# Batched transformer block: sixteen-head attention, normalisations and a ternary-weight feed-forward

A Trainium2 kernel in raw Bass, and a series of changes to it. Each change is traced through the code, then its result is given.

Every engine runs the same sequence of turns: turn i prepares batch i+2, attends to batch i, post-processes batch i-1 and finishes batch i-2, in 32 steps `s` on every engine but SP. The first and last turns are unrolled, and the middle ones run in a hardware loop whose counts come from a register. PSUM is used whole: four banks for `scoresT`, two for `scores`, one for `sums` and one for `misc`, which many small matmuls and transposes share through `take_misc`. Scores are built from bf16 parts of q and k, with the negated row maximum added as extra rows before `ACT.Exp`. Results are announced by counted semaphores, and `wait` turns a batch index into the count that must be reached.

## The inputs

The reference program's inputs, by name, type and shape:

~~~text
L0_attn_embedded: float32 [16, 512, 128]
L0_attn_Wq: float32 [128, 128]
L0_attn_bq: float32 [128]
L0_attn_Wk: float32 [128, 128]
L0_attn_bk: float32 [128]
L0_attn_Wv: float32 [128, 128]
L0_attn_bv: float32 [128]
L0_attn_gamma: float32 [128]
L0_attn_beta: float32 [128]
L0_ffn_w_up: float32 [512, 128]
L0_ffn_w_down: float32 [128, 512]
~~~

## The kernel

This version passes the check below. Parts that the changes do not touch are left out, as marked.

~~~python
from contextlib import ExitStack
import numpy as np
import concourse.bass as bass
from concourse import mybir
F32 = mybir.dt.float32
BF16 = mybir.dt.bfloat16
ALU = mybir.AluOpType
ACT = mybir.ActivationFunctionType
AX_X = mybir.AxisListType.X
P = 128
B, S, D = 16, 512, 128
H, HD = 16, 8
FF = 512
T = S // P
FT = FF // P
PAIRS = H // 2
QUADS = H // 4
UNITS = PAIRS * T
STEPS = QUADS * T
LEAD = 24
LAG = 4
RING = 8
Q_PART = (0, 0, 1, 1, 0, 2)
K_PART = (0, 1, 0, 1, 2, 0)
ROWS = len(Q_PART) * HD
ROWS_M = ROWS + 2
INV_SQRT_S = float(1.0 / np.float32(np.sqrt(S)))
LN_EPS = 1e-5
RMS_EPS = 1e-8
DMA = 16
class Turn:
    def __init__(self, offset, reg=None):
        self.offset, self.reg = offset, reg
    def plus(self, n):
        return Turn(self.offset + n, self.reg)
    @property
    def buf(self):
        return self.offset % 2
    @property
    def index(self):
        return self.offset if self.reg is None else self.reg * 2 + self.offset
    def count(self, per, n):
        c = per * self.offset + n
        return c if self.reg is None else self.reg * (2 * per) + c
def wait(eng, sem, turn, per, n, then=None):
    c = turn.count(per, n)
    if turn.reg is None and c < 1:
        return
    eng.wait_ge(sem, c)
    if then is not None and turn.reg is not None:
        eng.sem_inc(then, 1)
def build(nc, x, wq, bq, wk, bk, wv, bv, gamma, beta, w_up, w_down, out):
    with ExitStack() as ctx:
        def sb(name, shape, dt=F32):
            return ctx.enter_context(nc.sbuf_tensor(name, shape, dt))
        def sem(name):
            return ctx.enter_context(nc.semaphore(name))
        scoresT = [ctx.enter_context(nc.psum_tensor(f"scoresT{n}", [P, 2, S], F32)) for n in range(2)]
        scores = [ctx.enter_context(nc.psum_tensor(f"scores{n}", [P, S], F32)) for n in range(2)]
        sums = ctx.enter_context(nc.psum_tensor("sums", [P, S], F32))
        misc = ctx.enter_context(nc.psum_tensor("misc", [P, S], F32))
        sums_q = sums[:, :].rearrange("p (r a) -> p a r", a=S // 32)
        misc_t = misc[:, :].rearrange("p (t c) -> p t c", t=T)
        xn_dram = nc.dram_tensor("xn_dram", [B, S, D], F32).ap()
        part_dram = nc.dram_tensor("part_dram", [2, H, ROWS, S], BF16).ap()
        shift_dram = nc.dram_tensor("shift_dram", [2, 2, H // 2, S], BF16).ap()
        ident = sb("ident", [P, P])
        ident16 = sb("ident16", [P, P], BF16)
        ones = sb("ones", [P, P])
        exponents = sb("exponents", [P, 3, T])
        w_nat = sb("w_nat", [P, 3, D])
        wT = sb("wT", [P, 3, D])
        bias = sb("bias", [P, 2])
        bv_b = sb("bv_b", [P, D])
        gamma_b = sb("gamma_b", [P, D])
        beta_b = sb("beta_b", [P, D])
        ff_nat = sb("ff_nat", [P, 2, FF])
        ff_abs = sb("ff_abs", [P, 2, 2])
        ff_pos = sb("ff_pos", [P, FF])
        ff_neg = sb("ff_neg", [P, FF])
# ... lines 81 to 87 left out
        valid_v = sb("valid_v", [P, T])
        xn = sb("xn", [P, T, D])
        xs = sb("xs", [P, T, D])
        xs_neg = sb("xs_neg", [P, T, D])
        xnT = sb("xnT", [P, S])
        qk = sb("qk", [P, 2, S])
        parts = sb("parts", [P, 3, 2, S], BF16)
        v_tok = sb("v_tok", [P, T, D])
        q_rows = [sb(f"q_rows{n}", [P, PAIRS, S], BF16) for n in range(2)]
        k_rows = [sb(f"k_rows{n}", [P, PAIRS, S], BF16) for n in range(2)]
        v_one = [sb(f"v_one{n}", [P, T, QUADS, 4, 32]) for n in range(2)]
        v_only = [sb(f"v_only{n}", [P, T, QUADS, 4, 32]) for n in range(2)]
        one_only = [sb(f"one_only{n}", [P, T, 2, 32]) for n in range(2)]
        neg_max = sb("neg_max", [P, H, T])
        shift = [sb(f"shift{g}", [P, 2, H // 2, T], BF16) for g in range(2)]
        shiftT = [sb(f"shiftT{g}", [2 * (H // 2) * T, P], BF16) for g in range(2)]
        probs = [sb(f"probs{n}", [P, 2, S]) for n in range(RING)]
        diag = [sb(f"diag{n}", [P, 2, P]) for n in range(RING)]
        sums_sb = [sb(f"sums_sb{g}", [P, S // 32, 32]) for g in range(2)]
        sums_t = [sb(f"sums_t{g}", [P, S // 32, 2, 16]) for g in range(2)]
        x_res = sb("x_res", [P, T, D])
        xn_res = sb("xn_res", [P, T, D])
        inv_den = sb("inv_den", [P, S // 32, 2])
        z = sb("z", [P, T, D])
        z_neg = sb("z_neg", [P, T, D])
        x1 = sb("x1", [P, T, D])
        a_out = sb("a_out", [P, T, D])
        b_out = sb("b_out", [P, T, D])
        y = sb("y", [P, T, D])
        xr = sb("xr", [P, T, D])
        stat = {n: sb(f"stat_{n}", [P, T, 6]) for n in "abcd"}
        mv = {n: sb(f"mv_{n}", [P, T, 2]) for n in "abcd"}
        rs = {n: sb(f"rs_{n}", [P, 4, T]) for n in "abc"}
        xrT = sb("xrT", [P, S])
        up_sb = sb("up_sb", [P, FT, S])
        hT = sb("hT", [P, FT, S])
        h2 = sb("h2", [P, FT, S])
        ssq = sb("ssq", [P, T])
        rs_d = sb("rs_d", [P, 6, T])
        t_sb = sb("t_sb", [P, T, D])
        o_sb = sb("o_sb", [P, T, D])
        names = """weights_in ff_in consts_set ident_set ident_made w_transposed w_copied abs_done abs_summed
            thr_done pos_done neg_done tern_done diff_done ternary_done ffT_done ffT_copied rows_cleared""".split()
        names += """x_loaded stat1_done mv1_done eps1_done rs1_done xn_done mr_done valid_done xneg_done xs_done
            xn_stored xnT_ready xnT_copied q_ready q_copied k_ready k_copied v_ready v_added v_done
            hi_done mid_left mid_done low_done parts_stored rows_loaded v_placed""".split()
        names += """scoresT_ready exp_done masked summed sums_copied scores_ready max_done
            shift_hi shift_lo shift_ready shift_copied shift_stored shift_loaded""".split()
        names += """res_loaded sumsT_done inv_done z_scaled zneg_done z_done x1_done
            stata mva epsa rsa norma gam_done beta_done statb mvb epsb rsb normb y_done
            statc mvc epsc powc mulc addc invc rsc xr_done xrT_ready xrT_copied up_ready up_copied gelu_done
            h2_done ssq_ready ssq_copied msq_done rmsh_done rmsh_eps invh_done sqh_done
            t_ready t_copied statd mvd vard_done epsd powd rsd normd o_done stored""".split()
        sm = {n: sem("s_" + n) for n in names}
        setup = sm["rows_cleared"]
        def to_rows(src, n):
            return src.rearrange("(o n) -> o n", o=1).broadcast_to([P, n])
        block = ctx.enter_context(nc.Block())
        def turns(eng, body):
            for i in range(-2, 3):
                body(Turn(i))
            with eng.Fori(1, (B - 4) // 2) as k:
                for u in (1, 2):
                    body(Turn(u, k))
            for i in range(B - 3, B + 2):
                body(Turn(i))
        def has(turn, what):
            if turn.reg is not None:
                return True
            i = turn.offset
            return {"attend": 0 <= i < B, "ahead": 0 <= i + 1 < B, "prepare": 0 <= i + 2 < B,
                    "post": 0 <= i - 1 < B, "finish": 0 <= i - 2 < B}[what]
        def units_of_max(turn, s):
            u = s + LEAD
            if u < UNITS:
                return (turn, u) if has(turn, "attend") else None
            return (turn.plus(1), u - UNITS) if has(turn, "ahead") else None
        def step_of(turn, s):
            w = (s - LAG) // 2
            if s % 2:
                return None
            if w < 0:
                return (turn.plus(-1), w + STEPS) if has(turn, "post") else None
            return (turn, w) if has(turn, "attend") else None
        @block.sync
        def _(sp):
# ... lines 174 to 179 left out
            sp.dma_start(ff_nat[:, 0, :].rearrange("p (t d) -> p t d", t=FT),
                         w_up.rearrange("(t p) d -> p t d", p=P)).then_inc(sm["ff_in"], DMA)
            sp.dma_start(ff_nat[:, 1, :], w_down).then_inc(sm["ff_in"], DMA)
            def shift_out(b, g):
                wait(sp, sm["shift_copied"], b, 2, g + 1, setup)
                wait(sp, sm["shift_loaded"], b, 4 * DMA, 2 * DMA * (g - 1), setup)
                sp.dma_start(shift_dram[g].rearrange("c h (t q) -> (c h t) q", t=T),
                             shiftT[g][:, :]).then_inc(sm["shift_stored"], DMA)
                wait(sp, sm["shift_stored"], b, 2 * DMA, DMA * (g + 1), setup)
                for hp in range(2):
                    sp.dma_start(q_rows[b.buf][64 * hp + ROWS:64 * hp + ROWS_M, 4 * g:4 * g + 4, :],
                                 shift_dram[g].rearrange("c (r hp) q -> hp c r q", hp=2)[hp]
                                 ).then_inc(sm["shift_loaded"], DMA)
            def body(i):
                post, fin, prep = i.plus(-1), i.plus(-2), i.plus(2)
                if has(i, "prepare"):
                    wait(sp, sm["xn_done"], prep, 1, 0, setup)
                    sp.dma_start(x_in[:, :, :], x[prep.index].rearrange("(t p) d -> p t d", p=P)
                                 ).then_inc(sm["x_loaded"], DMA)
                if has(i, "post"):
                    wait(sp, sm["y_done"], post, 1, 0, setup)
                    wait(sp, sm["xn_stored"], post, DMA, DMA, setup)
                    sp.dma_start(x_res[:, :, :], x[post.index].rearrange("(t p) d -> p t d", p=P)
                                 ).then_inc(sm["res_loaded"], DMA)
                    sp.dma_start(xn_res[:, :, :], xn_dram[post.index].rearrange("(t p) d -> p t d", p=P)
                                 ).then_inc(sm["res_loaded"], DMA)
                if has(i, "finish"):
                    wait(sp, sm["o_done"], fin, 1, 1, setup)
                    sp.dma_start(out[fin.index].rearrange("(t p) d -> p t d", p=P),
                                 o_sb[:, :, :]).then_inc(sm["stored"], DMA)
                if has(i, "prepare"):
                    wait(sp, sm["xn_done"], prep, 1, 1, setup)
                    sp.dma_start(xn_dram[prep.index].rearrange("(t p) d -> p t d", p=P),
                                 xn[:, :, :]).then_inc(sm["xn_stored"], DMA)
                if has(i, "attend"):
                    shift_out(i, 1)
                if has(i, "prepare"):
                    wait(sp, sm["rows_loaded"], prep, 4 * DMA, 0, setup)
                    for which, part_of in ((0, Q_PART), (1, K_PART)):
                        wait(sp, sm["low_done"], prep, 2, which + 1, setup)
                        for slot, part in enumerate(part_of):
                            sp.dma_start(part_dram[which, :, HD * slot:HD * slot + HD, :],
                                         parts[:, part, which, :]).then_inc(sm["parts_stored"], DMA)
                if has(i, "ahead"):
                    shift_out(i.plus(1), 0)
                if has(i, "prepare"):
                    wait(sp, sm["parts_stored"], prep, 12 * DMA, 12 * DMA, setup)
                    wait(sp, sm["scoresT_ready"], i, UNITS, UNITS, setup)
                    if prep.reg is None and prep.offset < 2:
                        sp.wait_ge(sm["rows_cleared"], 1)
                    for which, rows in ((0, q_rows), (1, k_rows)):
                        for hp in range(2):
                            sp.dma_start(rows[prep.buf][64 * hp:64 * hp + ROWS, :, :],
                                         part_dram[which].rearrange("(r hp) k q -> hp k r q", hp=2)[hp]
                                         ).then_inc(sm["rows_loaded"], DMA)
# ... lines 235 to 238 left out
        def _(pe):
            reads = []
            def take_misc(reader):
                if reads:
                    wait(pe, *reads[-1])
                reads.append(reader)
            pe.wait_ge(sm["weights_in"], 8 * DMA)
            pe.wait_ge(sm["ident_made"], 2)
            for n in range(3):
                last = nc.tensor.transpose(misc[:, n * P:(n + 1) * P], w_nat[:, n, :], ident[:, :])
            last.then_inc(sm["w_transposed"], 1)
            pe.wait_ge(sm["consts_set"], 1)
            pe.wait_ge(sm["abs_done"], 1)
            nc.tensor.matmul(sums[:, 0:2], ones[:, :], ff_abs[:, 0, :], start=True, stop=True
                             ).then_inc(sm["abs_summed"], 1)
            pe.wait_ge(sm["ternary_done"], 2)
            for n in range(2):
                for t in range(FT):
                    last = nc.tensor.transpose(scoresT[0][:, n, t * P:(t + 1) * P],
                                               ff_nat[:, n, t * P:(t + 1) * P], ident[:, :])
            last.then_inc(sm["ffT_done"], 1)
            pe.wait_ge(sm["ffT_copied"], 1)
            pe.wait_ge(sm["w_copied"], 1)
            def score_unit(b, s):
                pair, kt = 2 * (s // 8) + s % 2, (s // 2) % T
                if s % 16 == 0:
                    wait(pe, sm["shift_loaded"], b, 4 * DMA, 2 * DMA * (s // 16 + 1))
                wait(pe, sm["exp_done"], b, UNITS, s - 1)
                for hp in range(2):
                    r = slice(64 * hp, 64 * hp + ROWS_M)
                    last = nc.tensor.matmul(scoresT[s % 2][:, hp, :], k_rows[b.buf][r, pair, kt * P:(kt + 1) * P],
                                            q_rows[b.buf][r, pair, :], start=True, stop=True)
                last.then_inc(sm["scoresT_ready"], 1)
            def max_unit(b, u):
                pair, qt = u // T, u % T
                if u == 0:
                    wait(pe, sm["rows_loaded"], b, 4 * DMA, 4 * DMA)
                for hp in range(2):
                    r = slice(64 * hp, 64 * hp + ROWS)
                    wait(pe, sm["max_done"], b, 2 * UNITS, 2 * u - 1 + hp)
                    nc.tensor.matmul(scores[hp][:, :], q_rows[b.buf][r, pair, qt * P:(qt + 1) * P],
                                     k_rows[b.buf][r, pair, :], start=True, stop=True
                                     ).then_inc(sm["scores_ready"], 1)
            def sum_step(b, w):
                quad, kt = w // T, w % T
                i, g = quad % 2, quad // 2
                if w == 0:
                    wait(pe, sm["v_placed"], b, 1, 1)
                if i == 0 and kt == 0:
                    wait(pe, sm["sums_copied"], b, 2, g)
                wait(pe, sm["masked"], b, UNITS, 2 * w + 2)
                n = (2 * w) % RING
                first, final = i == 0 and kt == 0, i == 1 and kt == T - 1
                for j in range(4):
                    nc.tensor.matmul(sums[32 * j:32 * j + 32, kt * P:], one_only[b.buf][:, kt, i, :],
                                     probs[n + j // 2][:, j % 2, kt * P:], start=first, stop=False)
                if kt:
                    for j in range(4):
                        nc.tensor.matmul(sums[32 * j:32 * j + 32, 0:kt * P], v_one[b.buf][:, kt, quad, j, :],
                                         probs[n + j // 2][:, j % 2, 0:kt * P], start=False, stop=False)
                for j in range(4):
                    last = nc.tensor.matmul(sums[32 * j:32 * j + 32, kt * P:(kt + 1) * P],
                                            v_only[b.buf][:, kt, quad, j, :], diag[n + j // 2][:, j % 2, :],
                                            start=False, stop=final)
                last.then_inc(sm["summed"], 1)
            def transpose4(src, ready):
                for t in range(T):
                    last = nc.tensor.transpose(misc_t[:, t, :], src(t), ident[:, :])
                last.then_inc(sm[ready], 1)
            def shift_transpose(b, g):
                take_misc((sm["shift_copied"], b, 2, g + 1))
                wait(pe, sm["shift_lo"], b, 2, g + 1, setup)
                nc.tensor.transpose(misc[0:64, 0:64].bitcast(BF16), shift[g][:, :, :, :].rearrange(
                    "p c h t -> p (c h t)"), ident16[:, :]).then_inc(sm["shift_ready"], 1)
            def body(i):
                post, prep = i.plus(-1), i.plus(2)
                reads.clear()
                if has(i.plus(-1), "post"):
                    reads.append((sm["t_copied"], i.plus(-2), 1, 1))
                elif has(i.plus(-1), "ahead"):
                    reads.append((sm["shift_copied"], i, 2, 1))
                for s in range(UNITS):
                    if has(i, "attend"):
                        score_unit(i, s)
                    if units_of_max(i, s):
                        max_unit(*units_of_max(i, s))
                    if step_of(i, s):
                        sum_step(*step_of(i, s))
                    if has(i, "post"):
                        if s == 14:
                            take_misc((sm["xrT_copied"], post, 1, 1))
                            wait(pe, sm["xr_done"], post, 1, 1)
                            transpose4(lambda t: xr[:, t, :], "xrT_ready")
                        if 15 <= s < 15 + FT:
                            f = s - 15
                            take_misc((sm["up_copied"], post, FT, f + 1))
                            if f == 0:
                                wait(pe, sm["xrT_copied"], post, 1, 1)
                            nc.tensor.matmul(misc[:, :], upT[:, f * P:(f + 1) * P], xrT[:, :],
                                             start=True, stop=True).then_inc(sm["up_ready"], 1)
                        if s == 26:
                            take_misc((sm["ssq_copied"], post, 1, 1))
                            wait(pe, sm["h2_done"], post, FT, FT)
                            for t in range(T):
                                for f in range(FT):
                                    last = nc.tensor.matmul(misc[:, t:t + 1], h2[:, f, t * P:(t + 1) * P],
                                                            ones[:, 0:1], start=f == 0, stop=f == FT - 1)
                            last.then_inc(sm["ssq_ready"], 1)
                        if 27 <= s < 27 + T:
                            t = s - 27
                            if t == 0:
                                take_misc((sm["t_copied"], post, 1, 1))
                                wait(pe, sm["gelu_done"], post, 1, 1)
                            for f in range(FT):
                                last = nc.tensor.matmul(misc_t[:, t, :], hT[:, f, t * P:(t + 1) * P],
# ... lines 354 to 356 left out
                    if has(i, "prepare"):
                        if s == 6:
                            take_misc((sm["xnT_copied"], prep, 1, 1))
                            wait(pe, sm["xs_done"], prep, 1, 1)
                            transpose4(lambda t: xs[:, t, :], "xnT_ready")
                        if s == 7:
                            take_misc((sm["q_copied"], prep, 1, 1))
                            wait(pe, sm["xnT_copied"], prep, 1, 1)
                            nc.tensor.matmul(misc[:, :], wT[:, 0, :], xnT[:, :], start=True, stop=True
                                             ).then_inc(sm["q_ready"], 1)
# ... lines 367 to 382 left out
        def _(act):
            act.wait_ge(sm["w_transposed"], 1)
            nc.scalar.copy(wT[:, :, :], misc[:, 0:3 * P].rearrange("p (n d) -> p n d", n=3)
                           ).then_inc(sm["w_copied"], 1)
            act.wait_ge(sm["ffT_done"], 1)
            nc.scalar.copy(upT[:, :], scoresT[0][:, 0, :])
            nc.scalar.copy(downT[:, :, :], scoresT[0][:, 1, :].rearrange("p (t d) -> p t d", t=FT)
                           ).then_inc(sm["ffT_copied"], 1)
            def body(i):
                post, prep = i.plus(-1), i.plus(2)
                for s in range(UNITS):
                    if has(i, "attend"):
                        wait(act, sm["scoresT_ready"], i, UNITS, s + 1)
                        wait(act, sm["summed"], i, STEPS, s // 2 - RING // 2 + 1)
                        nc.scalar.activation(probs[s % RING][:, :, :], scoresT[s % 2][:, :, :], ACT.Exp,
                                             scale=INV_SQRT_S).then_inc(sm["exp_done"], 1)
                    if s == 18 and has(i, "attend"):
                        wait(act, sm["summed"], i, STEPS, STEPS // 2)
                        wait(act, sm["sumsT_done"], i, 2, 0)
                        nc.scalar.copy(sums_sb[0][:, :, :], sums_q).then_inc(sm["sums_copied"], 1)
                    if has(i, "post"):
                        if s == 2:
                            wait(act, sm["summed"], post, STEPS, STEPS)
                            wait(act, sm["sumsT_done"], post, 2, 0)
                            nc.scalar.copy(sums_sb[1][:, :, :], sums_q).then_inc(sm["sums_copied"], 1)
                        if s == 14:
                            wait(act, sm["xrT_ready"], post, 1, 1)
                            wait(act, sm["up_ready"], post, FT, 0)
                            nc.scalar.copy(xrT[:, :], misc[:, :]).then_inc(sm["xrT_copied"], 1)
                        if 15 <= s < 15 + FT:
                            f = s - 15
                            wait(act, sm["up_ready"], post, FT, f + 1)
                            wait(act, sm["gelu_done"], post, 1, 0)
                            nc.scalar.copy(up_sb[:, f, :], misc[:, :]).then_inc(sm["up_copied"], 1)
                        if s == 18:
                            wait(act, sm["up_copied"], post, FT, FT)
                            wait(act, sm["t_ready"], post, 1, 0)
                            wait(act, sm["h2_done"], post, FT, 0)
                            nc.scalar.activation(hT[:, :, :], up_sb[:, :, :], ACT.Gelu
                                                 ).then_inc(sm["gelu_done"], 1)
                        if s == 30:
                            wait(act, sm["t_ready"], post, 1, 1)
                            wait(act, sm["normd"], post, 1, 0)
                            nc.scalar.copy(t_sb[:, :, :], misc_t).then_inc(sm["t_copied"], 1)
                    if has(i, "prepare"):
                        if s == 6:
                            wait(act, sm["xnT_ready"], prep, 1, 1)
                            wait(act, sm["v_ready"], prep, 1, 0)
                            nc.scalar.copy(xnT[:, :], misc[:, :]).then_inc(sm["xnT_copied"], 1)
                        for at, which, n in ((7, "q", 0), (8, "k", 1)):
                            if s == at:
                                wait(act, sm[which + "_ready"], prep, 1, 1)
                                wait(act, sm["low_done"], prep, 2, n - 1)
                                nc.scalar.activation(qk[:, n, :], misc[:, :], ACT.Identity, bias=bias[:, n:n + 1],
                                                     scale=1.0).then_inc(sm[which + "_copied"], 1)
                    for at, g, b, part in ((9, 1, i, "attend"), (24, 0, i.plus(1), "ahead")):
                        if s == at and has(i, part):
                            wait(act, sm["shift_ready"], b, 2, g + 1)
                            wait(act, sm["shift_stored"], b, 2 * DMA, DMA * (g - 1))
                            nc.scalar.copy(shiftT[g][:, :], misc[0:64, 0:64].bitcast(BF16)
                                           ).then_inc(sm["shift_copied"], 1)
            turns(act, body)
        @block.vector
        def _(dve):
# ... lines 447 to 452 left out
            nc.vector.tensor_scalar(ff_abs[:, 1, :], sums[:, 0:2], 1.0 / (FF * D), 0.5, ALU.mult, ALU.mult
                                    ).then_inc(sm["thr_done"], 1)
            dve.wait_ge(sm["thr_done"], 1)
            nc.vector.tensor_scalar(ff_abs[:, 0, :], ff_abs[:, 1, :], -1.0, None, ALU.mult
                                    ).then_inc(sm["thr_done"], 1)
            dve.wait_ge(sm["thr_done"], 2)
            for n in range(2):
                nc.vector.tensor_scalar(ff_pos[:, :], ff_nat[:, n, :], ff_abs[:, 1, n:n + 1], None, ALU.is_gt
                                        ).then_inc(sm["pos_done"], 1)
                nc.vector.tensor_scalar(ff_neg[:, :], ff_nat[:, n, :], ff_abs[:, 0, n:n + 1], None, ALU.is_lt
                                        ).then_inc(sm["neg_done"], 1)
                dve.wait_ge(sm["neg_done"], n + 1)
                nc.vector.tensor_tensor(ff_pos[:, :], ff_pos[:, :], ff_neg[:, :], ALU.subtract
                                        ).then_inc(sm["tern_done"], 1)
                dve.wait_ge(sm["tern_done"], n + 1)
                nc.vector.tensor_tensor(ff_neg[:, :], ff_pos[:, :], ff_nat[:, n, :], ALU.subtract
                                        ).then_inc(sm["diff_done"], 1)
                dve.wait_ge(sm["diff_done"], n + 1)
                nc.vector.tensor_tensor(ff_nat[:, n, :], ff_nat[:, n, :], ff_neg[:, :], ALU.add
                                        ).then_inc(sm["ternary_done"], 1)
                dve.wait_ge(sm["ternary_done"], n + 1)
            def statistics(b, src, st, mv_, st_sem, mv_sem):
                for t in range(T):
                    last = nc.vector.bn_stats(st[:, t, :], src[:, t, :])
                last.then_inc(sm[st_sem], 1)
                wait(dve, sm[st_sem], b, 1, 1, setup)
                for t in range(T):
                    last = nc.vector.bn_aggr(mv_[:, t, :], st[:, t, :])
                last.then_inc(sm[mv_sem], 1)
            def normalise(dst, src, mv_, scale, done):
                for t in range(T):
                    last = nc.vector.tensor_scalar(dst[:, t, :], src[:, t, :], mv_[:, t, 0:1], scale[:, t:t + 1],
                                                   ALU.subtract, ALU.mult)
                last.then_inc(sm[done], 1)
            def split_shift(b, g):
                wait(dve, sm["max_done"], b, 2 * UNITS, UNITS * (g + 1))
                wait(dve, sm["shift_ready"], b, 2, g - 1)
                nc.vector.tensor_copy(shift[g][:, 0], neg_max[:, 8 * g:8 * g + 8, :]).then_inc(sm["shift_hi"], 1)
                wait(dve, sm["shift_hi"], b, 2, g + 1)
                nc.vector.tensor_tensor(shift[g][:, 1], neg_max[:, 8 * g:8 * g + 8, :], shift[g][:, 0],
                                        ALU.subtract).then_inc(sm["shift_lo"], 1)
                wait(dve, sm["shift_lo"], b, 2, g + 1)
            def body(i):
                post, fin, prep = i.plus(-1), i.plus(-2), i.plus(2)
                for s in range(UNITS):
                    if units_of_max(i, s):
                        b, u = units_of_max(i, s)
                        for hp in range(2):
                            wait(dve, sm["scores_ready"], b, 2 * UNITS, 2 * u + hp + 1)
                            nc.vector.tensor_reduce(neg_max[:, 2 * (u // T) + hp, u % T:u % T + 1], scores[hp][:, :],
                                                    AX_X, ALU.max, negate=True).then_inc(sm["max_done"], 1)
                        if u % (UNITS // 2) == UNITS // 2 - 1:
                            split_shift(b, u // (UNITS // 2))
                    if has(i, "finish"):
                        if s == 1:
                            wait(dve, sm["rsd"], fin, 1, 1)
                            normalise(t_sb, t_sb, mv["d"], rs_d[:, 5, :], "normd")
                        if s == 2:
                            wait(dve, sm["normd"], fin, 1, 1)
                            wait(dve, sm["stored"], fin, DMA, 0)
                            nc.vector.tensor_tensor(o_sb[:, :, :], t_sb[:, :, :], y[:, :, :], ALU.add
                                                    ).then_inc(sm["o_done"], 1)
                    if has(i, "post"):
                        if s in (0, 4):
                            g = s // 4
                            wait(dve, sm["sums_copied"], post, 2, g + 1)
                            wait(dve, sm["x1_done"], post, 1, 0)
                            nc.vector.transpose(sums_t[g][:, :, :, :].rearrange("p a i c -> p (a i c)"),
                                                sums_sb[g][:, :, :].rearrange("p a r -> p (a r)")
                                                ).then_inc(sm["sumsT_done"], 1)
                            wait(dve, sm["sumsT_done"], post, 2, g + 1)
                            nc.vector.reciprocal(inv_den[:, :, :], sums_t[g][:, :, :, HD]).then_inc(sm["inv_done"], 1)
                            wait(dve, sm["inv_done"], post, 2, g + 1)
                            for i2 in range(2):
                                last = nc.vector.tensor_tensor(
                                    z[:, 2 * g + i2, :].rearrange("p (a c) -> p a c", c=HD), sums_t[g][:, :, i2, 0:HD],
                                    inv_den[:, :, i2].unsqueeze(2).broadcast_to([P, S // 32, HD]), ALU.mult)
                            last.then_inc(sm["z_scaled"], 1)
                        if s == 5:
                            wait(dve, sm["z_scaled"], post, 2, 2)
                            nc.vector.tensor_scalar(z_neg[:, :, :], z[:, :, :], 0.0, None, ALU.min
                                                    ).then_inc(sm["zneg_done"], 1)
                            wait(dve, sm["zneg_done"], post, 1, 1)
                            nc.vector.scalar_tensor_tensor(z[:, :, :], z[:, :, :], 0.0, z_neg[:, :, :],
                                                           ALU.max, ALU.add).then_inc(sm["z_done"], 1)
                        if s == 7:
                            wait(dve, sm["x1_done"], post, 1, 1)
                            statistics(post, x1, stat["a"], mv["a"], "stata", "mva")
                        if s == 8:
                            wait(dve, sm["rsa"], post, 1, 1)
                            normalise(a_out, x1, mv["a"], rs["a"][:, 1, :], "norma")
                        if s == 11:
                            wait(dve, sm["beta_done"], post, 1, 1)
                            statistics(post, a_out, stat["b"], mv["b"], "statb", "mvb")
                        if s == 12:
# ... lines 548 to 555 left out
                        if s == 26:
                            wait(dve, sm["ssq_ready"], post, 1, 1)
                            wait(dve, sm["msq_done"], post, 1, 0)
                            nc.vector.tensor_copy(ssq[:, :], misc[:, 0:T]).then_inc(sm["ssq_copied"], 1)
                        if s == 31:
                            wait(dve, sm["t_copied"], post, 1, 1)
# ... lines 562 to 594 left out
        def _(pool):
# ... lines 596 to 605 left out
            for n in range(2):
# ... lines 607 to 609 left out
                last = nc.gpsimd.memset(one_only[n][:, :, :, :], 0.0)
            last.then_inc(sm["rows_cleared"], 1)
            pool.wait_ge(sm["rows_cleared"], 1)
            def rsqrt_of(b, mv_, r, eps_sem, done):
                nc.gpsimd.tensor_scalar(r[:, 0, :], mv_[:, :, 1], LN_EPS, None, ALU.add).then_inc(sm[eps_sem], 1)
                wait(pool, sm[eps_sem], b, 1, 1, setup)
                nc.gpsimd.tensor_tensor(r[:, 1, :], r[:, 0, :], exponents[:, 0, :], ALU.pow).then_inc(sm[done], 1)
            def place_values(b, quad):
                c = 16 * (quad % 2)
                v = v_tok[:, :, 32 * quad:32 * quad + 32].rearrange("p t (j c) -> p t j c", j=4)
                one = valid_v[:, :].unsqueeze(2).unsqueeze(3).broadcast_to([P, T, 4, HD])
                nc.gpsimd.tensor_copy(v_only[b.buf][:, :, quad, :, c:c + HD], v)
                nc.gpsimd.tensor_copy(v_one[b.buf][:, :, quad, :, c:c + HD], v)
                return nc.gpsimd.tensor_copy(v_one[b.buf][:, :, quad, :, c + HD:c + 2 * HD], one)
            def split(b, n, s):
                if s == 0:
                    wait(pool, sm[("q_copied", "k_copied")[n]], b, 1, 1, setup)
                    wait(pool, sm["parts_stored"], b, 12 * DMA, 0, setup)
                    nc.gpsimd.tensor_copy(parts[:, 0, n, :], qk[:, n, :]).then_inc(sm["hi_done"], 1)
                if s == 1:
                    wait(pool, sm["hi_done"], b, 2, n + 1, setup)
                    nc.gpsimd.tensor_tensor(qk[:, n, :], qk[:, n, :], parts[:, 0, n, :], ALU.subtract
                                            ).then_inc(sm["mid_left"], 1)
                if s == 2:
                    wait(pool, sm["mid_left"], b, 2, n + 1, setup)
                    nc.gpsimd.tensor_copy(parts[:, 1, n, :], qk[:, n, :]).then_inc(sm["mid_done"], 1)
                if s == 3:
                    wait(pool, sm["mid_done"], b, 2, n + 1, setup)
                    nc.gpsimd.tensor_tensor(parts[:, 2, n, :], qk[:, n, :], parts[:, 1, n, :], ALU.subtract
                                            ).then_inc(sm["low_done"], 1)
            def body(i):
                post, fin, prep, ahead = i.plus(-1), i.plus(-2), i.plus(2), i.plus(1)
                for s in range(UNITS):
# ... lines 643 to 666 left out
                    if has(i, "post"):
                        if s == 5:
                            wait(pool, sm["z_done"], post, 1, 1, setup)
                            wait(pool, sm["res_loaded"], post, 2 * DMA, 2 * DMA, setup)
                            wait(pool, sm["norma"], post, 1, 0, setup)
                            nc.gpsimd.tensor_tensor(x1[:, :, :], xn_res[:, :, :], z[:, :, :], ALU.add
                                                    ).then_inc(sm["x1_done"], 1)
                        if s == 7:
                            wait(pool, sm["mva"], post, 1, 1, setup)
# ... lines 676 to 715 left out
                        if 21 <= s < 21 + FT:
                            f = s - 21
                            wait(pool, sm["gelu_done"], post, 1, 1, setup)
                            wait(pool, sm["ssq_ready"], post, 1, 0, setup)
                            nc.gpsimd.tensor_tensor(h2[:, f, :], hT[:, f, :], hT[:, f, :], ALU.mult
                                                    ).then_inc(sm["h2_done"], 1)
                        if s == 27:
                            wait(pool, sm["ssq_copied"], post, 1, 1, setup)
                            nc.gpsimd.tensor_scalar(rs_d[:, 0, :], ssq[:, :], 1.0 / FF, None, ALU.mult
                                                    ).then_inc(sm["msq_done"], 1)
                            wait(pool, sm["msq_done"], post, 1, 1, setup)
                            nc.gpsimd.tensor_tensor(rs_d[:, 1, :], rs_d[:, 0, :], exponents[:, 1, :], ALU.pow
                                                    ).then_inc(sm["rmsh_done"], 1)
# ... lines 729 to 752 left out
_INS = ["L0_attn_embedded", "L0_attn_Wq", "L0_attn_bq", "L0_attn_Wk", "L0_attn_bk", "L0_attn_Wv", "L0_attn_bv",
        "L0_attn_gamma", "L0_attn_beta", "L0_ffn_w_up", "L0_ffn_w_down"]
def kernel(**inputs):
# ... lines 756 to 759 left out
    for name in _INS:
        a = np.ascontiguousarray(inputs[name])
        arrays[f"in_{name}_dram"] = a
        args.append(nc.dram_tensor(f"in_{name}_dram", a.shape, mybir.dt.from_np(a.dtype), kind="ExternalInput").ap())
    args.append(nc.dram_tensor("out_0_dram", (B, S, D), F32, kind="ExternalOutput").ap())
# ... lines 765 to 768 left out
~~~

## The check

Each version is built for the chip and then run in the instruction-level simulator with its race detector on. The run must end, and the outputs must be finite and agree with the reference within bounds. A version can fail by a data race (a PSUM bank conflict among them), a semaphore race, a deadlock, NaN or inf, wrong values, a read of memory that it has not written, or a refusal by the build. The simulator fills memory that was never written with NaN and refuses most reads of bytes that still belong to an earlier tile.

## Change 1, to the kernel above

~~~diff
--- before.py
+++ after.py
@@ -48,7 +48,7 @@
         return
     eng.wait_ge(sem, c)
     if then is not None and turn.reg is not None:
-        eng.sem_inc(then, 1)
+        eng.wait_ge(then, 1)
 def build(nc, x, wq, bq, wk, bk, wv, bv, gamma, beta, w_up, w_down, out):
     with ExitStack() as ctx:
         def sb(name, shape, dt=F32):
~~~

Inside the hardware loop, the helper `wait` now follows a register-based wait with a wait for its `then` semaphore, `rows_cleared`, to reach 1, where it used to increment that semaphore. Two things are to be checked: whether `rows_cleared` reaches 1 without depending on any engine held at these new waits, and whether each preceding `eng.wait_ge(sem, c)` still orders the instruction that comes after the pair.

`last.then_inc(sm["rows_cleared"], 1)` hangs on a GpSimd memset in setup, and `pool.wait_ge(sm["rows_cleared"], 1)` follows it before Pool's `body`. The new wait is met only where `turn.reg is not None`, that is at indices 3 to 12. In turns -2 and -1 SP runs `sp.wait_ge(sm["rows_cleared"], 1)` and only afterwards issues the loads behind `rows_loaded`. TensorE needs `rows_loaded` at 64 for `max_unit` of batch 0, at s = 8 of turn -1, and VectorE there needs the `scores_ready` that this matmul gives. ScalarE's calls of `wait` pass no `then`. All four engines that can meet the new wait therefore arrive with the count already at 1, and none is held.

`eng.wait_ge(sem, c)` keeps its place and its count `c`. The new wait follows it in the same engine's instruction stream, and the guarded instruction follows both, so `shift_lo` still precedes the transpose of `shift[g]`. The increments that disappear are needed by nobody: the waits on `rows_cleared`, old and new, ask for 1.

Verdict: it passes the check.

Result: the version passed the check.

## Change 2, to the kernel above

~~~diff
--- before.py
+++ after.py
@@ -121,13 +121,16 @@
         xrT = sb("xrT", [P, S])
         up_sb = sb("up_sb", [P, FT, S])
         hT = sb("hT", [P, FT, S])
-        h2 = sb("h2", [P, FT, S])
+        h2 = up_sb
+        ff_nat = hT[:, 0:2, :]
+        ff_pos, ff_neg = up_sb[:, 0, :], up_sb[:, 1, :]
+        ssqf = sb("ssqf", [P, S])
         ssq = sb("ssq", [P, T])
         rs_d = sb("rs_d", [P, 6, T])
         t_sb = sb("t_sb", [P, T, D])
         o_sb = sb("o_sb", [P, T, D])
         names = """weights_in ff_in consts_set ident_set ident_made w_transposed w_copied abs_done abs_summed
-            thr_done pos_done neg_done tern_done diff_done ternary_done ffT_done ffT_copied rows_cleared""".split()
+            thr_done pos_done neg_done tern_done diff_done ternary_done ffT_done ffT_copied rows_cleared ones_set""".split()
         names += """x_loaded stat1_done mv1_done eps1_done rs1_done xn_done mr_done valid_done xneg_done xs_done
             xn_stored xnT_ready xnT_copied q_ready q_copied k_ready k_copied v_ready v_added v_done
             hi_done mid_left mid_done low_done parts_stored rows_loaded v_placed""".split()
~~~

The change makes `h2` and the setup buffers `ff_nat`, `ff_pos` and `ff_neg` views of `up_sb` and `hT`, and adds an `ssqf` buffer and an `ones_set` semaphore. Two things are to be checked: whether the next batch's copies into `up_sb` come after the `ssq_ready` matmuls have read `h2`, and whether all setup accesses through `hT` and `up_sb` finish before the batch loop first writes them.

ScalarE writes `up_sb[:, f, :]` after `wait(act, sm["up_ready"], post, FT, f + 1)`. For batch b that count comes from an `upT` matmul issued one turn after the `ssq_ready` matmuls of batch b-1, which stand at s = 26. The Trainium skill, page "TensorE: Matmul & The Clock Gate", states that matmuls start and complete in program order, so those reads of `h2` are over. Inside one batch Pool waits for `gelu_done`, given by the Gelu that read all of `up_sb`, before it overwrites it, and TensorE waits for `h2_done` at 4 more per batch before reading.

In setup VectorE's last use of `ff_nat` and `ff_neg` is the add that brings `ternary_done` to 2, and `ff_pos` is last read before it, by the subtract that gives the `diff_done` for which the add waits. TensorE waits for 2, transposes `ff_nat`, and the last transpose gives `ffT_done`. ScalarE waits for that before its `body`, whose first write of `up_sb` is at s = 15 of turn 1 and of `hT` at s = 18. Pool's squares follow that Gelu. Space also fits: `ssqf` takes 2048 bytes per partition where `h2` took 8192.

Verdict: it passes the check.

Result: the version passed the check.

## Change 3, on top of change 1

~~~diff
--- before.py
+++ after.py
@@ -59,7 +59,6 @@
         scores = [ctx.enter_context(nc.psum_tensor(f"scores{n}", [P, S], F32)) for n in range(2)]
         sums = ctx.enter_context(nc.psum_tensor("sums", [P, S], F32))
         misc = ctx.enter_context(nc.psum_tensor("misc", [P, S], F32))
-        sums_q = sums[:, :].rearrange("p (r a) -> p a r", a=S // 32)
         misc_t = misc[:, :].rearrange("p (t c) -> p t c", t=T)
         xn_dram = nc.dram_tensor("xn_dram", [B, S, D], F32).ap()
         part_dram = nc.dram_tensor("part_dram", [2, H, ROWS, S], BF16).ap()
@@ -103,11 +102,10 @@
         shiftT = [sb(f"shiftT{g}", [2 * (H // 2) * T, P], BF16) for g in range(2)]
         probs = [sb(f"probs{n}", [P, 2, S]) for n in range(RING)]
         diag = [sb(f"diag{n}", [P, 2, P]) for n in range(RING)]
-        sums_sb = [sb(f"sums_sb{g}", [P, S // 32, 32]) for g in range(2)]
-        sums_t = [sb(f"sums_t{g}", [P, S // 32, 2, 16]) for g in range(2)]
+        sums_sb = [sb(f"sums_sb{g}", [P, S]) for g in range(2)]
         x_res = sb("x_res", [P, T, D])
         xn_res = sb("xn_res", [P, T, D])
-        inv_den = sb("inv_den", [P, S // 32, 2])
+        inv_den = sb("inv_den", [P, T, 4, 2])
         z = sb("z", [P, T, D])
         z_neg = sb("z_neg", [P, T, D])
         x1 = sb("x1", [P, T, D])
@@ -133,7 +131,7 @@
             hi_done mid_left mid_done low_done parts_stored rows_loaded v_placed""".split()
         names += """scoresT_ready exp_done masked summed sums_copied scores_ready max_done
             shift_hi shift_lo shift_ready shift_copied shift_stored shift_loaded""".split()
-        names += """res_loaded sumsT_done inv_done z_scaled zneg_done z_done x1_done
+        names += """res_loaded zT_ready inv_done z_scaled zneg_done z_done x1_done
             stata mva epsa rsa norma gam_done beta_done statb mvb epsb rsb normb y_done
             statc mvc epsc powc mulc addc invc rsc xr_done xrT_ready xrT_copied up_ready up_copied gelu_done
             h2_done ssq_ready ssq_copied msq_done rmsh_done rmsh_eps invh_done sqh_done
@@ -143,13 +141,14 @@
         def to_rows(src, n):
             return src.rearrange("(o n) -> o n", o=1).broadcast_to([P, n])
         block = ctx.enter_context(nc.Block())
+        LOOP = (1, (B - 2) // 2)
         def turns(eng, body):
-            for i in range(-2, 3):
+            for i in range(-2, 2):
                 body(Turn(i))
-            with eng.Fori(1, (B - 4) // 2) as k:
-                for u in (1, 2):
+            with eng.Fori(*LOOP) as k:
+                for u in range(2):
                     body(Turn(u, k))
-            for i in range(B - 3, B + 2):
+            for i in range(B - 2, B + 2):
                 body(Turn(i))
         def has(turn, what):
             if turn.reg is not None:
@@ -325,6 +324,11 @@
                     if step_of(i, s):
                         sum_step(*step_of(i, s))
                     if has(i, "post"):
+                        if s in (0, 4):
+                            g = s // 4
+                            take_misc((sm["z_scaled"], post, 2, g + 1))
+                            wait(pe, sm["sums_copied"], post, 2, g + 1)
+                            transpose4(lambda t: sums_sb[g][:, t * P:(t + 1) * P], "zT_ready")
                         if s == 14:
                             take_misc((sm["xrT_copied"], post, 1, 1))
                             wait(pe, sm["xr_done"], post, 1, 1)
@@ -398,13 +402,13 @@
                                              scale=INV_SQRT_S).then_inc(sm["exp_done"], 1)
                     if s == 18 and has(i, "attend"):
                         wait(act, sm["summed"], i, STEPS, STEPS // 2)
-                        wait(act, sm["sumsT_done"], i, 2, 0)
-                        nc.scalar.copy(sums_sb[0][:, :, :], sums_q).then_inc(sm["sums_copied"], 1)
+                        wait(act, sm["zT_ready"], i, 2, 0)
+                        nc.scalar.copy(sums_sb[0][:, :], sums[:, :]).then_inc(sm["sums_copied"], 1)
                     if has(i, "post"):
                         if s == 2:
                             wait(act, sm["summed"], post, STEPS, STEPS)
-                            wait(act, sm["sumsT_done"], post, 2, 0)
-                            nc.scalar.copy(sums_sb[1][:, :, :], sums_q).then_inc(sm["sums_copied"], 1)
+                            wait(act, sm["zT_ready"], post, 2, 0)
+                            nc.scalar.copy(sums_sb[1][:, :], sums[:, :]).then_inc(sm["sums_copied"], 1)
                         if s == 14:
                             wait(act, sm["xrT_ready"], post, 1, 1)
                             wait(act, sm["up_ready"], post, FT, 0)
@@ -515,18 +519,16 @@
                     if has(i, "post"):
                         if s in (0, 4):
                             g = s // 4
-                            wait(dve, sm["sums_copied"], post, 2, g + 1)
+                            wait(dve, sm["zT_ready"], post, 2, g + 1)
                             wait(dve, sm["x1_done"], post, 1, 0)
-                            nc.vector.transpose(sums_t[g][:, :, :, :].rearrange("p a i c -> p (a i c)"),
-                                                sums_sb[g][:, :, :].rearrange("p a r -> p (a r)")
-                                                ).then_inc(sm["sumsT_done"], 1)
-                            wait(dve, sm["sumsT_done"], post, 2, g + 1)
-                            nc.vector.reciprocal(inv_den[:, :, :], sums_t[g][:, :, :, HD]).then_inc(sm["inv_done"], 1)
+                            zt = misc[:, :].rearrange("p (t j i c) -> p t j i c", t=T, j=4, i=2)
+                            nc.vector.reciprocal(inv_den[:, :, :, :], zt[:, :, :, :, HD]).then_inc(sm["inv_done"], 1)
                             wait(dve, sm["inv_done"], post, 2, g + 1)
+                            z6 = z[:, :, :].rearrange("p t (g i j c) -> p t g i j c", g=2, i=2, j=4)
                             for i2 in range(2):
                                 last = nc.vector.tensor_tensor(
-                                    z[:, 2 * g + i2, :].rearrange("p (a c) -> p a c", c=HD), sums_t[g][:, :, i2, 0:HD],
-                                    inv_den[:, :, i2].unsqueeze(2).broadcast_to([P, S // 32, HD]), ALU.mult)
+                                    z6[:, :, g, i2], zt[:, :, :, i2, 0:HD],
+                                    inv_den[:, :, :, i2].unsqueeze(3).broadcast_to([P, T, 4, HD]), ALU.mult)
                             last.then_inc(sm["z_scaled"], 1)
                         if s == 5:
                             wait(dve, sm["z_scaled"], post, 2, 2)
~~~

The change replaces the vector-engine transposes of `sums_sb` with tensor-engine transposes into `misc`, reads `z` from there, and lengthens the hardware loop. Two things are to be checked: whether `z6` puts each head's values at the rows and columns of `z` that `sums_q` and `sums_t` gave them, and whether `take_misc` with `z_scaled` keeps every writer of `misc` behind its previous reader.

Partition 32j + 16i + c of `sums` holds component c of head h = 8g + 4i + j, and the free index is the query q. In the version it starts from, `sums_q` splits q into 16r + a. The transpose works on 32×32 blocks, as the Trainium skill's page "VectorE: DVE Perf Modes" states, so the value lands at `z[32j + r, 2g + i, 8a + c]`. Since `xn_res` and `out` use `(t p) d`, that is row 32h + q // 16, column 8(q % 16) + c.

Now `transpose4` puts q = 128t + p on partition p of slice t, and `z6` orders the columns as g, i, j, c. The value goes to row q, column 8h + c. Row 40, column 42 should receive head 1, query 133, component 2, and receives head 5, query 40, component 2. `x1` adds this to `xn_res`, and `a_out` is normalised from `x1`, so the error flows on into `out`.

`take_misc` itself holds: s = 4 waits for `z_scaled` at 2·post + 1, and the next writer of `misc` waits for 2·post + 2. The values are finite and ordered, but they sit at wrong positions.

Verdict: it gives wrong values.

Result: the version gave wrong values.

~~~text
output 0 (16, 512, 128): relative error 6.896e-01 (under 2e-2 is asked for); farthest at (1, 60, 42): 6.432929039001465 for -5.168461799621582
~~~
